# A change to a kernel

A Trainium2 kernel in Tile. Each change is traced through the code before it is run; then its result is given, and at the end why.

## The inputs

The reference program's inputs, by name, type and shape:

~~~text
x: float32 [6250, 64]
src: int32 [200000]
dst: int32 [200000]
edge_attr_64: float32 [200000, 64]
edge_weight1: float32 [200000, 1]
L0_gnn_Wa: float32 [64, 64]
L0_gnn_att_w: float32 [128, 1]
L0_gnn_Wg: float32 [64, 64]
L0_gnn_gate_w: float32 [192, 1]
L1_gnn_eng: float32 [64]
L1_gnn_enb: float32 [64]
L1_gnn_eW1: float32 [64, 256]
L1_gnn_eb1: float32 [256]
L1_gnn_eW2: float32 [256, 64]
L1_gnn_eb2: float32 [64]
L1_gnn_Wq: float32 [3, 64, 64]
L1_gnn_bq: float32 [3, 64]
L1_gnn_Wkn: float32 [3, 64, 64]
L1_gnn_bkn: float32 [3, 64]
L1_gnn_Wke: float32 [3, 64, 64]
L1_gnn_bke: float32 [3, 64]
L1_gnn_Wvn: float32 [3, 64, 64]
L1_gnn_bvn: float32 [3, 64]
L1_gnn_Wve: float32 [3, 64, 64]
L1_gnn_bve: float32 [3, 64]
L1_gnn_Wself: float32 [3, 64, 64]
L1_gnn_bself: float32 [3, 64]
L1_gnn_Wih: float32 [3, 64, 64]
L1_gnn_bih: float32 [3, 64]
L1_gnn_Whh: float32 [3, 64, 64]
L1_gnn_bhh: float32 [3, 64]
L1_gnn_Wout: float32 [3, 64, 64]
L1_gnn_bout: float32 [3, 64]
L1_gnn_n1g: float32 [3, 64]
L1_gnn_n1b: float32 [3, 64]
L1_gnn_n2g: float32 [3, 64]
L1_gnn_n2b: float32 [3, 64]
L1_gnn_mW1: float32 [3, 64, 256]
L1_gnn_mb1: float32 [3, 256]
L1_gnn_mW2: float32 [3, 256, 64]
L1_gnn_mb2: float32 [3, 64]
L1_gnn_ng: float32 [64]
L1_gnn_nb: float32 [64]
~~~

## The kernel

This version passes the check below. Parts that the changes do not touch are left out, as marked.

~~~python
from contextlib import ExitStack
import concourse.bass as bass
import concourse.tile as tile
from concourse import bass_isa, mybir
from concourse.bass import ds
from concourse.masks import make_identity
from concourse._compat import with_exitstack
F32 = mybir.dt.float32
BF = mybir.dt.bfloat16
I32 = mybir.dt.int32
AF = mybir.ActivationFunctionType
ALU = mybir.AluOpType
AX = mybir.AxisListType
P = 128
D = 64
H = 8
HD = D // H
N = 6250
NB = 49
NP = NB * P
E = 200000
EC = 1568
EP = P * EC
EL = E - (P - 1) * EC
TT = 32
IT = EP // (P * TT)
ITF = E // (P * TT)
PL = (E - ITF * P * TT) // TT
RC = 16
K = 8
GB = 7
W0 = 132
W1 = 128
CB = 4
NEG = -3.0e38
SLOPE = 0.01
EPS = 1e-5
CAPS = (50, 45, 43, 41, 40, 40, 39, 38, 38, 37, 37, 36, 36, 36, 35, 35, 35, 34, 34, 34, 33, 33, 33, 32, 32,
        32, 32, 31, 31, 31, 30, 30, 30, 29, 29, 29, 29, 28, 28, 27, 27, 27, 26, 26, 25, 25, 24, 23, 21)
LB = NB - 1
LN = N - LB * P
SPARE = P - LN
ORDER = (1, LB, 0) + tuple(range(2, LB))
CAPE = tuple(c + c % 2 for c in CAPS)
FIRST = tuple(sum(CAPS[:b]) for b in range(NB + 1))
SLOTS = FIRST[NB]
SUB = 4
SW = EC // SUB
R = 16
TOP = 512
V = 72
F0 = 131
FO = 66
CH = 24
GUESS = float(0x5F1FFFF9)
K1, K2 = 0.703952253, 2.38924456
KC = 1.0 / (0.5 * K1 * (1 + 3.2e-7)) ** 2
F16 = mybir.dt.float16
def bcast_rows(ap, n, parts):
    return bass.AP(tensor=ap.tensor, offset=ap.offset, ap=[[0, parts], [1, n]])
def cuts(c, last=False):
    if last:
        k = (c - 6) // 2 * 2
        return [(0, k), (k, c)]
    n = -(-c // CH)
    w = 2 * -(-c // (2 * n))
    return [(k, min(k + w, c)) for k in range(0, c, w)]
@with_exitstack
def gnn_resnorm(ctx: ExitStack, tc: tile.TileContext, ins: dict, out: bass.AP):
    nc = tc.nc
    PSUM = bass.MemoryType.PSUM
    const = ctx.enter_context(tc.tile_pool(name="fconst", bufs=1))
    keep = ctx.enter_context(tc.tile_pool(name="fkeep", bufs=1))
    dram = ctx.enter_context(tc.tile_pool(name="fdram", bufs=1, space=bass.MemoryType.DRAM))
    meta_d = dram.tile([EP, 2], I32, name="meta_d")
    t0_d = dram.tile([NP, F0], F32, name="ft0_d")
    own_d = dram.tile([NP, FO], F32, name="own_d")
    left_i = const.tile([P, SW], I32, name="left_i")
    nc.gpsimd.iota(left_i, pattern=[[-1, SW]], base=TOP, channel_multiplier=0)
    row_i = const.tile([P, 168], I32, name="frow_i")
    nc.gpsimd.iota(row_i, pattern=[[1, 168]], base=0, channel_multiplier=0)
    part_i = const.tile([P, P], I32, name="fpart_i")
    nc.gpsimd.iota(part_i, pattern=[[0, P]], base=0, channel_multiplier=1)
    ident = const.tile([P, P], F32, name="fident")
    make_identity(nc, ident)
    row_f = const.tile([P, P], F32, name="frow_f")
    nc.vector.tensor_copy(row_f, row_i[:, :P])
    norm_c = const.tile([P, 2, 2], F32, name="norm_c")
# ... lines 89 to 91 left out
    ones = const.tile([P, P], F32, name="fones")
    nc.vector.memset(ones, 1.0)
    st_i = keep.tile([P, NB], I32, name="st_i")
    id_i = keep.tile([P, NB], I32, name="id_i")
    off = keep.tile([P, NB], F32, name="off")
    end = keep.tile([P, NB], F32, name="end")
    has = keep.tile([P, NB], F32, name="fhas")
    hash_ = keep.tile([P, NB], F32, name="hash")
    rdeg = keep.tile([P, NB], F32, name="rdeg")
    flag = keep.tile([P, 1], I32, name="flag")
    with tc.tile_pool(name="hd", bufs=1) as hd, tc.tile_pool(name="hd2", bufs=2) as hd2, \
            tc.tile_pool(name="hd_ps", bufs=1, space=PSUM) as hps, tc.tile_pool(name="hd_ps2", bufs=3, space=PSUM) as hps2:
        di = hd.tile([P, EC], I32, name="fdi")
        dnx = hd.tile([P, 1], I32, name="dnx")
        nc.vector.memset(di[96:P, EL:], N)
        nc.vector.memset(dnx, N)
        def load(t, a):
            nc.sync.dma_start(t[0:96, :], a[: 96 * EC].rearrange("(p c) -> p c", c=EC))
            nc.sync.dma_start(t[96 : P - 1, :], a[96 * EC : (P - 1) * EC].rearrange("(p c) -> p c", c=EC))
            nc.sync.dma_start(t[P - 1 : P, :EL], a[(P - 1) * EC :].unsqueeze(0))
# ... lines 112 to 115 left out
        meta = hd.tile([P, EC, 2], I32, name="fmeta")
        with tc.tile_pool(name="fraw", bufs=1) as raw:
            sr = raw.tile([P, EC], I32, name="fsr")
            wr = raw.tile([P, EC], I32, name="fwr")
# ... lines 120 to 126 left out
        wcat = hd.tile([P, 132], F32, name="fwcat")
# ... lines 128 to 133 left out
        av = hd.tile([P, 2, D], F32, name="fav")
        nc.sync.dma_start(av.rearrange("p a d -> p (a d)"), bcast_rows(ins["L0_gnn_att_w"], 2 * D, P))
        xs = hd.tile([P, NB, D], F32, name="xs")
        own = hd.tile([P, NB, FO], F32, name="fown")
# ... lines 138 to 141 left out
        row_h = hd.tile([P, 168], F16, name="frow_h")
        nc.vector.tensor_copy(row_h, row_i)
        part_f = hd.tile([P, P], F32, name="fpart_f")
        nc.vector.tensor_copy(part_f, part_i)
        before = hd.tile([P, P], F32, name="fbefore")
        nc.vector.tensor_tensor(before, part_f, row_f, ALU.is_lt)
        befm_h = hd.tile([P, P], BF, name="befm_h")
        nc.vector.tensor_scalar(befm_h, before, -1.0, None, ALU.add)
        ones_h = hd.tile([P, P], BF, name="ones_h")
        nc.vector.memset(ones_h, 1.0)
        shift = hd.tile([NB, NB], F32, name="shift")
        nc.vector.scalar_tensor_tensor(shift, part_f[:NB, :NB], 1.0, row_f[:NB, :NB], op0=ALU.add, op1=ALU.is_equal)
        vrow = hd.tile([P, V], F16, name="vrow")
        nc.vector.tensor_scalar(vrow, row_f[:, :V], -1.0, float(V - 1), ALU.mult, ALU.add)
        real_i = hd.tile([P, NB], I32, name="real_i")
        nc.gpsimd.iota(real_i, pattern=[[P, NB]], base=0, channel_multiplier=1)
        real = hd.tile([P, NB], F32, name="real")
        nc.vector.tensor_scalar(real, real_i, float(N), None, ALU.is_lt)
        left = hd.tile([P, 1, SW], F32, name="left")
        nc.vector.tensor_copy(left[:, 0, :], left_i)
        nc.vector.memset(left[:, :, 0:1], 0.0)
        capt = hd.tile([P, NB], F32, name="capt")
        limt = hd.tile([P, NB], F32, name="limt")
# ... lines 165 to 175 left out
        spare = hd.tile([P, 2], F32, name="spare")
        nc.vector.tensor_scalar(spare[:, 0:1], part_f[:, 0:1], float(LN), None, ALU.is_ge)
        nc.vector.tensor_scalar(spare[:, 1:2], part_f[:, 0:1], float(LN), None, ALU.is_lt)
        lend = hd.tile([P, P], F32, name="lend")
        nc.vector.scalar_tensor_tensor(lend, part_f, float(LN), row_f, op0=ALU.add, op1=ALU.is_equal)
        step = hd.tile([P, SUB, SW], F32, name="step")
        sf = step.rearrange("p s c -> p (s c)")
        key = hd.tile([P, SUB, SW], F32, name="key")
# ... lines 184 to 186 left out
        nc.vector.scalar_tensor_tensor(key, step, 1.0, left.to_broadcast([P, SUB, SW]), op0=ALU.min, op1=ALU.mult)
        at = hd.tile([P, SUB, R + 1], F32, name="fat")
        nc.vector.memset(at[:, :, 0:1], float(TOP))
        lo_i = hd.tile([P, 2, SUB], I32, name="flo_i")
        nc.vector.tensor_single_scalar(lo_i[:, 0, :], d4[:, :, 0], P - 1, ALU.bitwise_and)
        nc.vector.tensor_single_scalar(lo_i[:, 1, :], d4[:, :, 0], 7, ALU.logical_shift_right)
        lo_h = hd.tile([P, 2, SUB], F16, name="flo_h")
        nc.vector.tensor_scalar(lo_h[:, 0, :], lo_i[:, 0, :], float(R), None, ALU.add)
        nc.vector.tensor_copy(lo_h[:, 1, :], lo_i[:, 1, :])
        ohl = hd.tile([P, SUB, P + 2 * R], F16, name="fohl")
        ohh = hd.tile([P, SUB, NB], F16, name="fohh")
# ... lines 198 to 201 left out
        cnt_h = hd.tile([P, SUB, R], F16, name="cnt_h")
        lw = hd.tile([P, SUB, R, NB], F16, name="flw")
        pd = hps.tile([NB, 512], F32, name="fpd")
# ... lines 205 to 215 left out
        degt = hd.tile([NB, 2 * P], F32, name="degt")
        nc.vector.memset(degt[:, P + R :], 0.0)
        nc.vector.tensor_copy(degt[:, : P + R], pd[:, : P + R])
        pn = hps.tile([P, 512], F32, name="fpn")
        nc.tensor.matmul(pn[:, :NB], degt[:, :P], ident[:NB, :NB], start=True, stop=False)
        nc.tensor.matmul(pn[:, :NB], degt[:, P:], shift, start=False, stop=True)
        deg = hd.tile([P, NB], F32, name="fdeg")
        nc.vector.tensor_tensor(deg, pn[:, :NB], real, ALU.mult)
        dm = hd.tile([P, NB], F16, name="fdm")
        nc.vector.tensor_scalar(dm, deg, float(V - 1), None, ALU.min)
        oh = hd.tile([P, NB, V], BF, name="foh")
        tsb = hd.tile([P, V, NB], F32, name="tsb")
        for c in range(7):
# ... lines 229 to 231 left out
            pt = hps2.tile([P, 512], F32, name="fpt")
            nc.tensor.matmul(pt[:, : 7 * V], ones_h, oh[:, bs, :].rearrange("p b v -> p (b v)"), start=True, stop=True)
            nc.scalar.copy(tsb[:, :, bs], pt[:, : 7 * V].rearrange("p (b v) -> p v b", b=7))
        ssb = hd.tile([P, V, NB], F32, name="ssb")
        tf = tsb.rearrange("p v b -> p (v b)")
        nc.vector.tensor_tensor_scan(ssb.rearrange("p v b -> p (v b)"), tf, tf, 0.0, ALU.add, ALU.max)
        rank = hd.tile([P, NB], F32, name="frank")
        for c in range(7):
            pt = hps2.tile([P, 512], F32, name="fpt")
# ... lines 241 to 244 left out
            sel = hd2.tile([P, 7, V], F32, name="fsel")
            nc.vector.tensor_tensor(sel, pv, oh[:, bs, :], ALU.mult)
            nc.vector.tensor_reduce(rank[:, bs], sel, AX.X, ALU.add)
        tot = hd.tile([NB, 1], F32, name="ftot")
        nc.tensor.matmul(pn[:NB, 128:129], deg, ones[:, 0:1], start=True, stop=True)
        nc.vector.tensor_copy(tot, pn[:NB, 128:129])
        totb = hd.tile([NB, P], F32, name="ftotb")
# ... lines 252 to 254 left out
        st_n = hd.tile([P, NB], I32, name="st_n")
        nc.vector.tensor_copy(st_n, pn[:, 192 : 192 + NB])
        vi = hd.tile([P, 2, NB], I32, name="fvi")
        nc.vector.tensor_single_scalar(vi[:, 0, :], st_n, 9, ALU.logical_shift_right)
        nc.vector.tensor_single_scalar(vi[:, 1, :], st_n, 511, ALU.bitwise_and)
        val = hd.tile([P, NB, 3], F16, name="fval")
        nc.vector.tensor_copy(val[:, :, 0:2], vi.rearrange("p k b -> p b k"))
        nc.vector.tensor_copy(val[:, :, 2], dm)
        rk_i = hd.tile([P, 3, NB], I32, name="rk_i")
        rk_h = hd.tile([P, 2, NB], F16, name="rk_h")
        pi = hps.tile([P, 512], F32, name="fpd")
        for c in range(7):
# ... lines 267 to 271 left out
            rl = hd2.tile([P, 7, P], F16, name="frl")
            nc.vector.tensor_tensor(rl, rk_h[:, 0, bs].unsqueeze(2).to_broadcast([P, 7, P]),
                                    row_h[:, :P].unsqueeze(1).to_broadcast([P, 7, P]), ALU.is_equal)
            rb = hd2.tile([P, 7, NB], F16, name="frb")
            nc.vector.tensor_tensor(rb, rk_h[:, 1, bs].unsqueeze(2).to_broadcast([P, 7, NB]),
                                    row_h[:, :NB].unsqueeze(1).to_broadcast([P, 7, NB]), ALU.is_equal)
            rv = hd2.tile([P, 7, 5, NB], F16, name="frv")
# ... lines 279 to 285 left out
        sv = hd.tile([P, 5, NB], F32, name="fsv")
        nc.vector.tensor_copy(sv.rearrange("p k b -> p (k b)"), pi[:, : 5 * NB])
        st_f = hd.tile([P, 2, NB], F32, name="st_f")
        dcap = hd.tile([P, NB], F32, name="dcap")
# ... lines 290 to 313 left out
        t0 = hd.tile([P, NB, F0], F32, name="ft0")
# ... lines 315 to 318 left out
        for b in range(0, NB, 6):
            nb = min(6, NB - b)
            px = hps.tile([P, 3 * P], F32, name="fpx")
# ... lines 322 to 326 left out
            xt = hd2.tile([P, 3 * P], F32, name="fxt")
            nc.scalar.copy(xt[:r, :w], px[:r, :w])
            for h in range(min(2, nb)):
                r = slice(h * D, (h + 1) * D)
                n = (nb + 1 - h) // 2
                pm = hps.tile([P, 3, 132], F32, name=f"fpm{h}")
# ... lines 333 to 342 left out
        bad = hd.tile([P, 2], F32, name="bad")
        nc.vector.scalar_tensor_tensor(key.rearrange("p s c -> p (s c)"), sf, -1.0, sf, op0=ALU.add, op1=ALU.mult,
                                       accum_out=bad[:, 0:1])
        vio = hd.tile([P, 4], F32, name="vio")
# ... lines 347 to 361 left out
def passes(ctx, tc, ins, out, meta_d, t0_d, own_d, ident, row_f, ones, norm_c, st_i, id_i, off, end, has, hash_, rdeg):
    nc = tc.nc
    PSUM = bass.MemoryType.PSUM
    st = ctx.enter_context(tc.tile_pool(name="st", bufs=1))
    lwp = ctx.enter_context(tc.tile_pool(name="flw", bufs=2))
    dram = ctx.enter_context(tc.tile_pool(name="pdram", bufs=1, space=bass.MemoryType.DRAM))
    tabs = [dram.tile([NP, W1], F32, name=f"tab{i}") for i in range(2)]
    ht_d = [[dram.tile([D + 1, P], F32, name=f"ht{i}_{b}_d") for b in range(NB)] for i in range(2)]
    x1_d = dram.tile([NP, D], F32, name="x1_d")
    ea_d = [dram.tile([P, CAPE[b] // 2 * P], F32, name=f"ea{b}_d") for b in range(NB)]
    x = st.tile([P, NB, D], F32, name="fx")
    q = st.tile([P, NB, D], F32, name="fq")
    idx = st.tile([P, SLOTS], I32, name="fidx")
    am = st.tile([P, SLOTS], F32, name="fam")
    hts = [st.tile([D + 1, P], F32, name=f"fht{i}") for i in range(3)]
# ... lines 377 to 379 left out
    ov0 = st.tile([P, 2 * D + 3], F32, name="ov0")
# ... lines 381 to 383 left out
    ov1 = st.tile([P, D + 2 * H], F32, name="ov1")
    nc.vector.memset(ov1, 0.0)
    nc.vector.memset(ov1[:, D : D + H], NEG)
    def weights(l):
        def g1(nm):
            return ins["L1_gnn_" + nm][l]
        w = {}
        w["wc"] = wc = lwp.tile([D + 1, 5 * D], F32, name="fwc")
        bx = lwp.tile([D + 1, 3 * D], F32, name="fbx")
# ... lines 393 to 401 left out
        w["wkv"] = lwp.tile([P, 2 * D], F32, name="fwkv")
# ... lines 403 to 405 left out
        w["wih"] = lwp.tile([D, D], F32, name="fwih")
        nc.sync.dma_start(w["wih"], g1("Wih"))
        w["wout"] = lwp.tile([D, D], F32, name="fwout")
        nc.sync.dma_start(w["wout"], g1("Wout"))
        w["m1"] = lwp.tile([D, 4 * D], F32, name="fm1")
        nc.sync.dma_start(w["m1"], g1("mW1"))
        w["m2"] = lwp.tile([P, 2, D], F32, name="fm2")
        nc.sync.dma_start(w["m2"], g1("mW2").rearrange("(s k) d -> k s d", k=P))
        w["mb1"] = lwp.tile([P, 2], F32, name="fmb1")
        with nc.allow_non_contiguous_dma(reason="a small bias"):
            nc.sync.dma_start(w["mb1"], g1("mb1").rearrange("(s k) -> k s", k=P))
        w["br"] = lwp.tile([1, 2, D], F32, name="fbr")
        nc.sync.dma_start(w["br"][:, 0, :], g1("bout").unsqueeze(0))
        nc.sync.dma_start(w["br"][:, 1, :], g1("mb2").unsqueeze(0))
        w["nrm"] = lwp.tile([D, 4], F32, name="fnrm")
# ... lines 421 to 423 left out
    def rsqrt(wk, v, n, name):
        y = wk.tile([P, n], F32, name=f"{name}_y")
        t = wk.tile([P, n], F32, name=f"{name}_t")
# ... lines 427 to 436 left out
    def norm(wk, dst, v):
        s6 = wk.tile([P, 6], F32, name="n_s6")
        mv = wk.tile([P, 2], F32, name="n_mv")
        vv = wk.tile([P, 2, 1], F32, name="n_vv")
        nc.vector.bn_stats(s6, v)
        nc.vector.bn_aggr(mv, s6)
        nc.vector.scalar_tensor_tensor(vv.rearrange("p k o -> p (k o)"), norm_c[:, 0], mv[:, 1:2], norm_c[:, 1],
                                       op0=ALU.mult, op1=ALU.add)
        r = rsqrt(wk, vv, 1, "n")
        nc.vector.tensor_scalar(dst, v, mv[:, 0:1], r, ALU.subtract, ALU.mult)
    def flip(wk, tps, v, name, scale=None, shift=None):
        pt = tps.tile([D, P], F32, name="f_tr" if scale is not None else "f_ta")
        nc.tensor.transpose(pt, v, ident)
        t = wk.tile([D, P], F32, name=name)
        if scale is None:
            nc.scalar.copy(t, pt)
        else:
            nc.scalar.activation(t, pt, AF.Identity, bias=shift, scale=scale)
        return t
    def prepare(wk, tps, mps, w, b, tab, hd):
        hn = wk.tile([P, D], F32, name="p_hn")
        norm(wk, hn, x[:, b, :])
        pt = tps.tile([D, P], F32, name="f_tr")
# ... lines 460 to 464 left out
        pm = mps.tile([P, 3 * D], F32, name="p_pm")
        nc.tensor.matmul(pm, ht, w["wc"][:, : 3 * D], start=True, stop=True)
        kv = wk.tile([P, 2 * D], F32, name="p_kv")
# ... lines 468 to 473 left out
    with tc.tile_pool(name="e1", bufs=1) as wp, tc.tile_pool(name="e_g", bufs=5) as gp, \
            tc.tile_pool(name="e_m", bufs=3) as mp, tc.tile_pool(name="e_x", bufs=2) as xp, \
            tc.tile_pool(name="e_w", bufs=2) as wk, tc.tile_pool(name="e_tr", bufs=2, space=PSUM) as tps, \
            tc.tile_pool(name="e_h", bufs=3, space=PSUM) as hps, tc.tile_pool(name="e_e", bufs=2, space=PSUM) as eps2, \
            tc.tile_pool(name="e_p", bufs=1, space=PSUM) as mps:
        w1 = wp.tile([P, 4 * D], F32, name="fw1")
        eg = wp.tile([P, 3], F32, name="feg")
# ... lines 481 to 485 left out
        w2 = wp.tile([P, 2, D], F32, name="fw2")
        nc.sync.dma_start(w2, ins["L1_gnn_eW2"].rearrange("(s k) d -> k s d", k=P))
        b1 = wp.tile([P, 2], F32, name="fb1")
        with nc.allow_non_contiguous_dma(reason="a small bias"):
            nc.sync.dma_start(b1, ins["L1_gnn_eb1"].rearrange("(s k) -> k s", k=P))
        g2 = wp.tile([P, D], F32, name="fg2")
        nc.sync.dma_start(g2, bcast_rows(ins["L0_gnn_gate_w"][D : 2 * D], D, P))
        got = {}
        def meet(b):
            c, ce, f = CAPS[b], CAPE[b], FIRST[b]
            me = mp.tile([P, c, 2], I32, name="me")
            nc.gpsimd.indirect_dma_start(out=me.rearrange("p c k -> p (c k)"), out_offset=None, in_=meta_d[:],
                                         in_offset=bass.IndirectOffsetOnAxis(ap=st_i[:, b : b + 1], axis=0))
            ow = mp.tile([P, FO], F32, name="ow")
            nc.gpsimd.indirect_dma_start(out=ow[:], out_offset=None, in_=own_d[:],
                                         in_offset=bass.IndirectOffsetOnAxis(ap=id_i[:, b : b + 1], axis=0))
            xe = xp.tile([P, ce, D], F32, name="xe")
# ... lines 503 to 505 left out
            vm = mp.tile([P, c], F32, name="vm")
            sw = mp.tile([P, c], F32, name="sw")
            wg = mp.tile([P, c], F32, name="wg")
            si = mp.tile([P, c], I32, name="si")
            s0 = mp.tile([P, 2], F32, name="s0")
# ... lines 511 to 517 left out
            ivm = mp.tile([P, c], F32, name="ivm")
# ... lines 519 to 523 left out
        def fetch(b):
            m = got[b]
            m["g"] = []
            for k0, k1 in cuts(CAPS[b], b == ORDER[-1]):
                g = gp.tile([P, CH, F0], F32, name="g0")
                for k in range(k0, k1):
                    nc.gpsimd.indirect_dma_start(
                        out=g[:, k - k0, :], out_offset=None, in_=t0_d[:],
                        in_offset=bass.IndirectOffsetOnAxis(ap=m["si"][:, k : k + 1], axis=0))
                m["g"].append((k0, k1, g))
        def features(b):
            ce, xe = CAPE[b], got[b]["xe"]
            sm = wk.tile([P, 3, ce], F32, name="f_sm")
# ... lines 537 to 539 left out
            for k0, k1 in cuts(ce):
                sq = wk.tile([P, CH, D], F32, name="f_sq")
# ... lines 542 to 547 left out
            for k0 in range(0, ce, 8):
                n = (min(k0 + 8, ce) - k0) // 2
                w = n * P
                pt = tps.tile([P, 4 * P], F32, name="f_tr")
# ... lines 552 to 554 left out
                xt = wk.tile([P, 4 * P], F32, name="f_xt")
                nc.scalar.activation(xt[:, :w], pt[:, :w], AF.Identity, bias=eg[:, 1:2], scale=eg[:, 0:1])
                pe = eps2.tile([P, 4 * P], F32, name="f_pe")
                hid = [wk.tile([P, 2, 4 * P], F32, name=f"f_hid{h}") for h in range(2)]
                for s in range(2):
                    for h in range(2):
                        r = slice(h * D, (h + 1) * D)
                        ph = hps.tile([P, 4 * P], F32, name="f_ph")
# ... lines 563 to 568 left out
                ea = wk.tile([P, 4 * P], F32, name="ea")
                nc.vector.tensor_scalar(ea[:, :w], pe[:, :w], eg[:, 2:3], None, ALU.add)
                nc.sync.dma_start(ea_d[b][:, k0 // 2 * P : k0 // 2 * P + w], ea[:, :w])
        def absorb(b):
            c, f, m = CAPS[b], FIRST[b], got.pop(b)
            ow, vm, wg = m["ow"], m["vm"], m["wg"]
            sc = wk.tile([P, 2, c], F32, name="a_sc")
            part = wk.tile([P, 4, 2, D], F32, name="a_part")
# ... lines 577 to 589 left out
            acc = wk.tile([P, 2 * D + 3], F32, name="a_acc")
# ... lines 591 to 604 left out
            o4 = wk.tile([P, 5], F32, name="a_o4")
# ... lines 606 to 609 left out
            if b == 0:
                o = ov0[:, 2 * D :]
                f2 = wk.tile([P, 3], F32, name="a_f2")
# ... lines 613 to 621 left out
            gm = wk.tile([P, D], F32, name="a_gm")
# ... lines 623 to 630 left out
            xr = wk.tile([P, D], F32, name="a_xr")
# ... lines 632 to 643 left out
    with tc.tile_pool(name="l1", bufs=1) as fp, tc.tile_pool(name="l_g", bufs=5) as gp, \
            tc.tile_pool(name="l_e", bufs=4) as ep, tc.tile_pool(name="l_w", bufs=2) as wk, \
            tc.tile_pool(name="l_k", bufs=3, space=PSUM) as kps, tc.tile_pool(name="l_tr", bufs=1, space=PSUM) as tps, \
            tc.tile_pool(name="l_m", bufs=3, space=PSUM) as mps:
        gb = fp.tile([P, 2, D], F32, name="fgb")
        nc.sync.dma_start(gb[:, 0, :], bcast_rows(ins["L1_gnn_ng"], D, P))
        nc.sync.dma_start(gb[:, 1, :], bcast_rows(ins["L1_gnn_nb"], D, P))
        for l in range(3):
# ... lines 652 to 655 left out
            def fetch1(b):
                f, gs = FIRST[b], []
                hv = wk.tile([D + 1, P], F32, name="hv", bufs=3)
                nc.sync.dma_start(hv, hd[b][:])
                xv = None
                if l == 2:
                    xv = wk.tile([P, D], F32, name="xv", bufs=3)
                    nc.sync.dma_start(xv, x1_d[b * P : (b + 1) * P])
                for k0, k1 in cuts(CAPS[b], b == ORDER[-1]):
                    ke = k1 + k1 % 2
                    ea = ep.tile([P, CH // 2 * P], F32, name="eal")
                    nc.sync.dma_start(ea[:, : (ke - k0) // 2 * P], ea_d[b][:, k0 // 2 * P : ke // 2 * P])
                    g = gp.tile([P, CH, W1], F32, name="g1")
                    for k in range(k0, k1):
                        nc.gpsimd.indirect_dma_start(
                            out=g[:, k - k0, :], out_offset=None, in_=tab[:],
                            in_offset=bass.IndirectOffsetOnAxis(ap=idx[:, f + k : f + k + 1], axis=0))
                    gs.append((k0, k1, g, ea))
                got[b] = (gs, hv, xv)
            def attend(b):
                c, f = CAPS[b], FIRST[b]
                gs, hv, xv = got.pop(b)
                al = wk.tile([P, c, H], F32, name="b_al")
                for k0, k1, g, ea in gs:
                    for u in range(k0, k1, 8):
                        n = min(u + 8, k1) - u
                        for h in range(min(2, n)):
                            r = slice(h * D, (h + 1) * D)
                            pk = kps.tile([P, 4, W1], F32, name="b_pk")
                            m = (n + 1 - h) // 2
                            for j in range(m):
                                k = (u - k0) // 2 + j
                                nc.tensor.matmul(pk[:, j, :], ea[r, k * P : (k + 1) * P], w["wkv"][r],
                                                 start=True, stop=True)
                            gu = g[:, u - k0 + h : u - k0 + n : 2, :]
                            nc.vector.tensor_add(gu, gu, pk[:, :m])
                    nk = k1 - k0
                    t = wk.tile([P, CH, D], F32, name="b_t")
                    nc.vector.tensor_tensor(t[:, :nk], g[:, :nk, :D], q[:, b, :].unsqueeze(1).to_broadcast([P, nk, D]),
                                            ALU.mult)
                    nc.vector.tensor_reduce(al[:, k0:k1], t[:, :nk].rearrange("p k (h d) -> p k h d", h=H), AX.X, ALU.add)
                nc.vector.tensor_tensor(al, al, am[:, f : f + c].unsqueeze(2).to_broadcast([P, c, H]), ALU.add)
                md = wk.tile([P, 2, H], F32, name="b_md")
                nc.vector.tensor_reduce(md[:, 0], al.rearrange("p k h -> p h k"), AX.X, ALU.max)
                nc.vector.tensor_tensor(al, al, md[:, 0].unsqueeze(1).to_broadcast([P, c, H]), ALU.subtract)
                nc.scalar.activation(al, al, AF.Exp)
                nc.vector.tensor_reduce(md[:, 1], al.rearrange("p k h -> p h k"), AX.X, ALU.add)
                ag = wk.tile([P, 4, D], F32, name="b_ag")
                for i, (k0, k1, g, ea) in enumerate(gs):
                    nk = k1 - k0
                    v = g[:, :nk, D:]
                    vh = v.rearrange("p k (h d) -> p k h d", h=H)
                    nc.vector.tensor_tensor(vh, vh, al[:, k0:k1].unsqueeze(3).to_broadcast([P, nk, H, HD]), ALU.mult)
                    nc.vector.tensor_reduce(ag[:, i, :], v.rearrange("p k d -> p d k"), AX.X, ALU.add)
                for i in range(1, len(gs)):
                    nc.vector.tensor_add(ag[:, 0, :], ag[:, 0, :], ag[:, i, :])
# ... lines 712 to 716 left out
                if b == 0:
                    f2 = wk.tile([P, 3, H], F32, name="b_f2")
# ... lines 719 to 734 left out
                pg = mps.tile([D, 2, P], F32, name="p_pm")
# ... lines 736 to 738 left out
                gt = wk.tile([D, 3, P], F32, name="b_gt")
# ... lines 740 to 743 left out
                po = mps.tile([P, 3 * D], F32, name="p_pm")
# ... lines 745 to 749 left out
                h2 = wk.tile([P, D], F32, name="b_h2")
                norm(wk, h2, xb)
                h2t = flip(wk, tps, h2, "b_h2t", w["nrm"][:, 2:3], w["nrm"][:, 3:4])
                hid = wk.tile([P, 2, P], F32, name="b_hid")
                ph = []
                for s in range(2):
                    ph.append(mps.tile([P, P], F32, name="p_pm"))
# ... lines 757 to 759 left out
                po = mps.tile([P, 3 * D], F32, name="p_pm")
# ... lines 761 to 767 left out
                y = wk.tile([P, 2, D], F32, name="b_y")
# ... lines 769 to 783 left out
def general(ctx: ExitStack, tc: tile.TileContext, ins: dict, out: bass.AP):
    nc = tc.nc
    PSUM = bass.MemoryType.PSUM
    def bcast_rows(ap, n, parts):
        return bass.AP(tensor=ap.tensor, offset=ap.offset, ap=[[0, parts], [1, n]])
    const = ctx.enter_context(tc.tile_pool(name="const", bufs=1))
    state = ctx.enter_context(tc.tile_pool(name="state", bufs=1))
    dram = ctx.enter_context(tc.tile_pool(name="dram", bufs=1, space=bass.MemoryType.DRAM))
    meta_s = dram.tile([EP, 2], I32, name="meta_s")
    attr_s = dram.tile([EP, D], F32, name="attr_s")
    ea_d = dram.tile([IT * P, TT * D], F32, name="ea_d")
    t0_d = dram.tile([NP, W0], F32, name="t0_d")
    t1_d = dram.tile([NP, W1], F32, name="t1_d")
    s0_d = dram.tile([EP + K, W0], F32, name="s0_d")
    s1_d = dram.tile([EP + K, W1], F32, name="s1_d")
    ident = const.tile([P, P], F32, name="ident")
    make_identity(nc, ident)
    ident_h = const.tile([P, P], BF, name="ident_h")
    nc.vector.tensor_copy(ident_h, ident)
    row_i = const.tile([P, P], I32, name="row_i")
    nc.gpsimd.iota(row_i, pattern=[[1, P]], base=0, channel_multiplier=0)
    row_h = const.tile([P, P], BF, name="row_h")
    nc.vector.tensor_copy(row_h, row_i)
    row_f = const.tile([P, P], F32, name="row_f")
    nc.vector.tensor_copy(row_f, row_i)
    part_i = const.tile([P, P], I32, name="part_i")
    nc.gpsimd.iota(part_i, pattern=[[0, P]], base=0, channel_multiplier=1)
    part_f = const.tile([P, P], F32, name="part_f")
    nc.vector.tensor_copy(part_f, part_i)
    before = const.tile([P, P], F32, name="before")
    nc.vector.tensor_tensor(before, part_f, row_f, ALU.is_lt)
    before_h = const.tile([P, P], BF, name="before_h")
    nc.vector.tensor_copy(before_h, before)
    ones = const.tile([P, P], F32, name="ones")
    nc.vector.memset(ones, 1.0)
    eps = const.tile([P, 1], F32, name="eps")
    nc.vector.memset(eps, EPS)
    deg = state.tile([P, NB], F32, name="deg")
    has = state.tile([P, NB], F32, name="has")
    start = state.tile([P, NB], F32, name="start")
    x1 = state.tile([P, NB, D], F32, name="x1")
    steer = state.tile([P, 2], I32, name="steer")
# ... lines 826 to 828 left out
    def layernorm(v, pool, nb, sq_name, affine=None):
        st = pool.tile([P, 2, nb], F32, name=f"{sq_name}_st")
        sq = pool.tile([P, nb, D], F32, name=f"{sq_name}_sq")
# ... lines 832 to 843 left out
    def edge_setup(pool):
        di = pool.tile([P, EC], I32, name="di")
# ... lines 846 to 848 left out
        meta = pool.tile([P, EC, 2], I32, name="meta")
        with tc.tile_pool(name="raw", bufs=1) as raw:
            sr = raw.tile([P, EC], I32, name="sr")
            wr = raw.tile([P, EC], I32, name="wr")
            dn = raw.tile([P, EC], I32, name="dn")
# ... lines 854 to 856 left out
            def load(t, a, shift=0):
                n = a.shape[0]
                for p0, p1 in ((0, 112), (112, 127)):
                    nc.sync.dma_start(
                        t[p0:p1, :], a[p0 * EC + shift : p1 * EC + shift].rearrange("(p c) -> p c", c=EC))
                rest = n - (P - 1) * EC - shift
                nc.sync.dma_start(t[P - 1 : P, :rest], a[(P - 1) * EC + shift :].unsqueeze(0))
# ... lines 864 to 869 left out
            viol = raw.tile([P, EC], F32, name="viol")
            nc.vector.tensor_tensor(viol, di, dn, ALU.is_gt)
            vs = raw.tile([P, 1], F32, name="vs")
            nc.vector.tensor_reduce(vs, viol, AX.X, ALU.max)
            va = raw.tile([P, 1], F32, name="va")
            nc.gpsimd.partition_all_reduce(va, vs, P, bass_isa.ReduceOp.max)
            nc.vector.tensor_copy(steer[:, 0:1], va)
            lo = pool.tile([P, EC], BF, name="lo")
            hi = pool.tile([P, EC], BF, name="hi")
# ... lines 879 to 884 left out
    def one_hots(pool, lo16, hi16, n):
        ohl = pool.tile([P, n, P], BF, name="ohl")
        ohh = pool.tile([P, n, NB], BF, name="ohh")
        nc.vector.tensor_tensor(ohl, lo16.unsqueeze(2).to_broadcast([P, n, P]),
                                row_h.unsqueeze(1).to_broadcast([P, n, P]), ALU.is_equal)
        nc.vector.tensor_tensor(ohh, hi16.unsqueeze(2).to_broadcast([P, n, NB]),
                                row_h[:, :NB].unsqueeze(1).to_broadcast([P, n, NB]), ALU.is_equal)
        return ohl, ohh
    def degrees(lo, hi):
        with tc.tile_pool(name="hist", bufs=2) as hp, tc.tile_pool(name="hist_ps", bufs=1, space=PSUM) as hps:
            pd = hps.tile([P, 512], F32, name="pd")
# ... lines 896 to 901 left out
            pt = hps.tile([P, 512], F32, name="pt")
            nc.tensor.matmul(pt[:NB, 0:1], deg, ones[:, 0:1], start=True, stop=True)
            tot = hp.tile([NB, 1], F32, name="tot")
            nc.vector.tensor_copy(tot, pt[:NB, 0:1])
            totb = hp.tile([NB, P], F32, name="totb")
            nc.vector.tensor_copy(totb, tot.to_broadcast([NB, P]))
            ps = hps.tile([P, 512], F32, name="ps")
# ... lines 909 to 911 left out
            dm = hp.tile([P, 2], F32, name="dm")
            nc.vector.tensor_reduce(dm[:, 0:1], deg, AX.X, ALU.max)
            nc.gpsimd.partition_all_reduce(dm[:, 1:2], dm[:, 0:1], P, bass_isa.ReduceOp.max)
            di = hp.tile([P, 1], I32, name="dmi")
            nc.vector.tensor_scalar(di, dm[:, 1:2], float(K - 1), None, ALU.add)
            nc.vector.tensor_single_scalar(steer[:, 1:2], di, K.bit_length() - 1, ALU.logical_shift_right)
    def sort_edges(meta, lo, hi):
        a = ins["edge_attr_64"]
        with tc.tile_pool(name="sort", bufs=2) as sp, tc.tile_pool(name="sort1", bufs=1) as s1, \
                tc.tile_pool(name="sort_ps", bufs=2, space=PSUM) as sps, \
                tc.tile_pool(name="sort_ps1", bufs=1, space=PSUM) as sps1:
            cnt = s1.tile([P, RC + 1, NB], F32, name="cnt")
            nc.vector.tensor_copy(cnt[:, RC, :], start)
            def step(c, whole):
                lo16 = sp.tile([P, RC], BF, name="lo16")
                hi16 = sp.tile([P, RC], BF, name="hi16")
                me16 = sp.tile([P, RC, 2], I32, name="me16")
                at16 = sp.tile([P, RC, D], F32, name="at16")
# ... lines 930 to 943 left out
                lof = sp.tile([P, RC], F32, name="lof")
                nc.vector.tensor_copy(lof, lo16)
                nc.vector.tensor_copy(cnt[:, 0, :], cnt[:, RC, :])
                posf = sp.tile([P, RC], F32, name="posf")
                pos = sp.tile([P, RC], I32, name="pos")
                for u in range(0, RC, 8):
                    ph = sps1.tile([P, 8, D], F32, name="ph")
# ... lines 951 to 954 left out
                    pg = sps1.tile([P, 8, D], F32, name="pg")
                    for q in range(u, u + 8, 4):
                        pr = sps.tile([P, 4, P], F32, name="pr")
# ... lines 958 to 960 left out
                        oht = sp.tile([P, 4, P], F32, name="oht")
                        nc.vector.tensor_scalar(oht, pr, part_f[:, 0:1], None, ALU.is_equal)
                        eq = sp.tile([P, 4, P], BF, name="eq")
# ... lines 964 to 971 left out
                    sel = sp.tile([P, 8, NB], F32, name="sel")
# ... lines 973 to 984 left out
    def edge_mlp_weights(pool):
        w = {}
        w["w1"] = pool.tile([P, 4 * D], F32, name="ew1")
        w["g"] = pool.tile([P, 1], F32, name="eg")
        w["b"] = pool.tile([P, 1], F32, name="eb")
        w["b2"] = pool.tile([P, 1], F32, name="eb2")
# ... lines 991 to 996 left out
        w["w2"] = pool.tile([P, 2, D], F32, name="ew2")
        nc.sync.dma_start(w["w2"], ins["L1_gnn_eW2"].rearrange("(s k) d -> k s d", k=P))
        w["b1"] = pool.tile([P, 2], F32, name="eb1")
# ... lines 1000 to 1002 left out
    def edge_mlp_compute(w, pool, psum, xe, ea):
        layernorm(xe, pool, TT, "em")
        xv = xe.rearrange("p t d -> p (t d)")
        for q in range(TT // 8):
            pt = psum.tile([P, 4, P], F32, name="em_t")
            for j in range(4):
                nc.tensor.transpose(pt[:, j, :], xv[:, (4 * q + j) * P : (4 * q + j + 1) * P], ident)
            xt = pool.tile([P, 4 * P], F32, name="em_xt")
            nc.vector.tensor_scalar(xt, pt.rearrange("p a b -> p (a b)"), w["g"], w["b"], ALU.mult, ALU.add)
            pe = psum.tile([P, 4 * P], F32, name="em_e")
            for h in range(2):
                r = slice(h * D, (h + 1) * D)
                hid = pool.tile([P, 2, 4 * P], F32, name="em_hid")
                for s in range(2):
                    ph = psum.tile([P, 4 * P], F32, name="em_h")
# ... lines 1018 to 1022 left out
    def edge_mlp(w, rows, full):
        with tc.tile_pool(name="mlp_io", bufs=1) as io, tc.tile_pool(name="mlp", bufs=2) as wk, \
                tc.tile_pool(name="mlp_ps", bufs=2, space=PSUM) as ps:
            def load(pipe, it):
                xe = pipe.intermediate_tile([P, TT, D], F32, name="xe")
                nc.sync.dma_start(xe.rearrange("p t d -> p (t d)"), rows(it, P))
                return xe
            def compute(pipe, it, xe):
                ea = pipe.intermediate_tile([P, TT * D], F32, name="ea")
                edge_mlp_compute(w, wk, ps, xe, ea)
                return ea
            def store(pipe, it, ea):
                nc.sync.dma_start(ea_d[ds(it * P, P), :], ea)
            tc.For_i_pipelined([load, compute, store], 0, full, pool=io, unroll=2)
            if full < IT:
                xe = wk.tile([P, TT, D], F32, name="xl")
                ea = wk.tile([P, TT * D], F32, name="el")
# ... lines 1040 to 1043 left out
    def edge_pass(table, width, rows_out, extra, combine):
        mv = meta_s.rearrange("(i p t) k -> (i p) (t k)", p=P, t=TT)
        ov = rows_out[:EP].rearrange("(i p t) c -> (i p) (t c)", p=P, t=TT)
        with tc.tile_pool(name="ep_io", bufs=1) as io, tc.tile_pool(name="ep_ps", bufs=4, space=PSUM) as ps:
            def load(pipe, it):
                me = pipe.intermediate_tile([P, TT, 2], I32, name="me")
                nc.sync.dma_start(me.rearrange("p t k -> p (t k)"), mv[ds(it * P, P), :])
                return me
            def gather(pipe, it, me):
                g = pipe.intermediate_tile([P, TT, width], F32, name="g")
                for t in range(TT):
                    nc.gpsimd.indirect_dma_start(
                        out=g[:, t, :], out_offset=None, in_=table[:],
                        in_offset=bass.IndirectOffsetOnAxis(ap=me[:, t, 0:1], axis=0))
                wt = pipe.intermediate_tile([P, TT], F32, name="wt")
                nc.gpsimd.tensor_copy(wt, me.bitcast(F32)[:, :, 1])
                return (g, wt, *extra(pipe, it))
            def finish(pipe, it, got):
                g = got[0]
                combine(ps, *got)
                nc.sync.dma_start(ov[ds(it * P, P), :], g.rearrange("p t c -> p (t c)"))
            tc.For_i_pipelined([load, gather, finish], 0, IT, pool=io, unroll=2)
    def node_pass(rows_in, width, rounds, absorb):
        with tc.tile_pool(name="np_s", bufs=1) as s, tc.tile_pool(name="np_g", bufs=2) as gp, \
                tc.tile_pool(name="np_w", bufs=1) as wk:
            pos = s.tile([P, NB], F32, name="np_pos")
            rem = s.tile([P, NB], F32, name="np_rem")
            nc.vector.tensor_copy(pos, start)
            nc.vector.tensor_copy(rem, deg)
            with tc.For_i(0, rounds) as _:
                idx = s.tile([P, NB], I32, name="np_idx")
                nc.vector.tensor_scalar_min(idx, pos, float(EP))
                for b in range(0, NB, GB):
                    g = gp.tile([P, GB, K * width], F32, name="np_rows")
# ... lines 1078 to 1081 left out
                    no = gp.tile([P, GB, K], F32, name="np_no")
# ... lines 1083 to 1087 left out
    def softmax_step(wk, al, m, den, heads):
        mn = wk.tile([P, GB, heads], F32, name="sm_mn")
        nc.vector.tensor_reduce(mn, al.rearrange("p b k h -> p b h k"), AX.X, ALU.max)
        nc.vector.tensor_tensor(mn, mn, m, ALU.max)
        corr = wk.tile([P, GB, heads], F32, name="sm_corr")
# ... lines 1093 to 1097 left out
        sm = wk.tile([P, GB, heads], F32, name="sm_sum")
# ... lines 1099 to 1102 left out
    def transpose_nodes(psum, pool, v, nb, name, scale=None, shift=None):
        pt = psum.tile([D, CB * P], F32, name="tr")
        for j in range(nb):
            nc.tensor.transpose(pt[:, j * P : (j + 1) * P], v[:, j, :], ident)
        t = pool.tile([D + 1, CB * P], F32, name=name)
        nc.gpsimd.memset(t[D : D + 1, :], 1.0)
        if scale is None:
            nc.vector.tensor_copy(t[:D, : nb * P], pt[:, : nb * P])
        else:
            nc.vector.tensor_scalar(t[:D, : nb * P], pt[:, : nb * P], scale, shift, ALU.mult, ALU.add)
        return t
    chunks = [(b, min(CB, NB - b)) for b in range(0, NB, CB)]
    loc0 = state.tile([P, NB, 2], F32, name="loc0")
    with tc.tile_pool(name="w0", bufs=1) as wp, tc.tile_pool(name="n0", bufs=2) as wk, \
            tc.tile_pool(name="n0_ps", bufs=2, space=PSUM) as ps:
        wcat = wp.tile([D, W0], F32, name="wcat")
# ... lines 1119 to 1122 left out
        for i, col in ((0, 128), (1, 130)):
            av = wp.tile([D, D], F32, name=f"av{i}")
# ... lines 1125 to 1127 left out
        for b, nb in chunks:
            xt = transpose_nodes(ps, wk, x1[:, b : b + nb, :], nb, "xt")
            t0 = wk.tile([P, CB, W0], F32, name="t0")
            for j in range(nb):
                pm = ps.tile([P, 512], F32, name="pm")
# ... lines 1133 to 1136 left out
        zr = wp.tile([K, W0], F32, name="zr")
# ... lines 1138 to 1140 left out
    with tc.tile_pool(name="edges", bufs=1) as ep:
# ... lines 1142 to 1148 left out
    def combine0(ps, g, wt):
        nc.vector.tensor_tensor(g[:, :, D:], g[:, :, D:], wt.unsqueeze(2).to_broadcast([P, TT, W0 - D]), ALU.mult)
    edge_pass(t0_d, W0, s0_d, lambda pipe, it: (), combine0)
    with tc.tile_pool(name="l0", bufs=1) as lp:
        m = lp.tile([P, NB, 1], F32, name="m0")
        den = lp.tile([P, NB, 1], F32, name="den0")
        acc = lp.tile([P, NB, D], F32, name="acc0")
        mx = lp.tile([P, NB, D], F32, name="mx0")
        mean = lp.tile([P, NB], F32, name="mean0")
# ... lines 1158 to 1162 left out
        def absorb0(wk, b, g, no):
            bs = slice(b, b + GB)
            nof = no.rearrange("p b k -> p (b k)")
            e = wk.tile([P, GB, K, 1], F32, name="e0")
# ... lines 1167 to 1173 left out
            t = wk.tile([P, GB * K, D], F32, name="t0w")
            r = wk.tile([P, GB, D], F32, name="r0w")
# ... lines 1176 to 1180 left out
            yes = wk.tile([P, GB * K], F32, name="yes0")
            nc.vector.tensor_scalar(yes, nof, -1.0, 1.0, ALU.mult, ALU.add)
            nc.vector.tensor_mul(yes, yes, g[:, :, 129])
            ms = wk.tile([P, GB], F32, name="ms0")
            nc.vector.tensor_reduce(ms, yes.rearrange("p (b k) -> p b k", k=K), AX.X, ALU.add)
            nc.vector.tensor_add(mean[:, bs], mean[:, bs], ms)
            t2 = wk.tile([P, GB * K, D], F32, name="t1w")
            r2 = wk.tile([P, GB, D], F32, name="r1w")
# ... lines 1189 to 1193 left out
        g2 = lp.tile([P, D], F32, name="g2")
        nc.sync.dma_start(g2, bcast_rows(ins["L0_gnn_gate_w"][D : 2 * D], D, P))
        gv = lp.tile([P, NB], F32, name="gv")
        tmp = lp.tile([P, NB], F32, name="tmp0")
# ... lines 1198 to 1214 left out
    x = state.tile([P, NB, D], F32, name="x")
    nc.vector.tensor_copy(x, x1)
    for l in range(3):
        def g1(nm):
            return ins["L1_gnn_" + nm][l]
        lw = tc.alloc_tile_pool(name=f"lw{l}", bufs=1)
        q = lw.tile([P, NB, D], F32, name="q")
        hs = lw.tile([P, NB, 2 * D], F32, name="hs")
        wc = lw.tile([D + 1, 5 * D], F32, name="wc")
# ... lines 1224 to 1226 left out
        bx = lw.tile([D + 1, 3 * D], F32, name="bx")
# ... lines 1228 to 1231 left out
        wkv = lw.tile([P, 2 * D], F32, name="wkv")
# ... lines 1233 to 1235 left out
        wih = lw.tile([D, D], F32, name="wih")
        nc.sync.dma_start(wih, g1("Wih"))
        wout = lw.tile([D + 1, D], F32, name="wout")
        nc.sync.dma_start(wout[:D], g1("Wout"))
        nc.sync.dma_start(wout[D : D + 1], g1("bout").unsqueeze(0))
        m1 = lw.tile([D, 4 * D], F32, name="m1")
        nc.sync.dma_start(m1, g1("mW1"))
        m2 = lw.tile([P, 2, D], F32, name="m2")
        nc.sync.dma_start(m2, g1("mW2").rearrange("(s k) d -> k s d", k=P))
        mb1 = lw.tile([P, 2], F32, name="mb1")
        with nc.allow_non_contiguous_dma(reason="a small bias"):
            nc.sync.dma_start(mb1, g1("mb1").rearrange("(s k) -> k s", k=P))
        mb2 = lw.tile([1, D], F32, name="mb2")
        nc.sync.dma_start(mb2, g1("mb2").unsqueeze(0))
        nrm = lw.tile([D, 4], F32, name="nrm")
        for i, nm in enumerate(("n1g", "n1b", "n2g", "n2b")):
            nc.sync.dma_start(nrm[:, i : i + 1], g1(nm).unsqueeze(1))
        with tc.tile_pool(name="na", bufs=2) as wk, tc.tile_pool(name="na1", bufs=1) as w1p, \
                tc.tile_pool(name="na_ps", bufs=2, space=PSUM) as ps:
            hn = w1p.tile([P, NB, D], F32, name="hn")
            nc.vector.tensor_copy(hn, x)
            layernorm(hn, w1p, NB, "ln1")
            for b, nb in chunks:
                ht = transpose_nodes(ps, wk, hn[:, b : b + nb, :], nb, "ht", nrm[:, 0:1], nrm[:, 1:2])
                kv = wk.tile([P, CB, W1], F32, name="kv")
                for j in range(nb):
                    pm = ps.tile([P, 512], F32, name="pm")
# ... lines 1263 to 1267 left out
        def extra(pipe, it):
            ea = pipe.intermediate_tile([P, TT * D], F32, name="ea1")
            nc.sync.dma_start(ea, ea_d[ds(it * P, P), :])
            return (ea,)
        def combine1(ps, g, wt, ea):
            gh = g.rearrange("p (j h) c -> p h j c", h=2)
            for u in range(0, TT // 2, 4):
                for h in range(2):
                    r = slice(h * D, (h + 1) * D)
                    pk = ps.tile([P, 4, W1], F32, name="pk")
                    for j in range(4):
                        nc.tensor.matmul(pk[:, j, :], ea[r, (u + j) * P : (u + j + 1) * P], wkv[r, :],
                                         start=True, stop=True)
                    nc.vector.tensor_add(gh[:, h, u : u + 4, :], gh[:, h, u : u + 4, :], pk)
        edge_pass(t1_d, W1, s1_d, extra, combine1)
        m = lw.tile([P, NB, H], F32, name="m1s")
        den = lw.tile([P, NB, H], F32, name="den1")
        acc = lw.tile([P, NB, D], F32, name="acc1")
# ... lines 1286 to 1288 left out
        def absorb1(wk, b, g, no):
            bs = slice(b, b + GB)
            t = wk.tile([P, GB * K, D], F32, name="t1w")
# ... lines 1292 to 1294 left out
            al = wk.tile([P, GB, K, H], F32, name="al1")
# ... lines 1296 to 1300 left out
            t2 = wk.tile([P, GB * K, D], F32, name="t2w")
            r = wk.tile([P, GB, D], F32, name="r1w")
# ... lines 1303 to 1315 left out
        with tc.tile_pool(name="nu", bufs=2) as wk, tc.tile_pool(name="nu_ps", bufs=2, space=PSUM) as ps:
            for b, nb in chunks:
                bs = slice(b, b + nb)
                at = transpose_nodes(ps, wk, acc[:, bs, :], nb, "at")
                pg = ps.tile([P, CB, D], F32, name="pg")
                for j in range(nb):
                    nc.tensor.matmul(pg[:, j, :], at[:D, j * P : (j + 1) * P], wih, start=True, stop=True)
                gt = wk.tile([P, CB, D], F32, name="gt")
                up = wk.tile([P, CB, D], F32, name="up")
# ... lines 1325 to 1330 left out
                po = ps.tile([P, CB, D], F32, name="pg")
# ... lines 1332 to 1334 left out
                h2 = wk.tile([P, CB, D], F32, name="h2")
# ... lines 1336 to 1338 left out
                hid = wk.tile([P, 2, CB * P], F32, name="hid")
                for s in range(2):
                    ph = ps.tile([P, CB * P], F32, name="ph")
# ... lines 1342 to 1344 left out
                po = ps.tile([P, CB, D], F32, name="pg")
# ... lines 1346 to 1352 left out
    with tc.tile_pool(name="fin", bufs=1) as fp:
        gb = fp.tile([P, 2, D], F32, name="gb")
# ... lines 1355 to 1361 left out
_INS = ['x', 'src', 'dst', 'edge_attr_64', 'edge_weight1', 'L0_gnn_Wa', 'L0_gnn_att_w', 'L0_gnn_Wg', 'L0_gnn_gate_w'] + [
# ... lines 1363 to 1366 left out
_OUTS = [((N, D), 'float32')]
def kernel(**inputs):
# ... lines 1369 to 1375 left out
    for name in _INS:
        a = _np.ascontiguousarray(inputs[name])
        arrays[f"in_{name}_dram"] = a
        args[name] = nc.dram_tensor(f"in_{name}_dram", a.shape, _mybir.dt.from_np(a.dtype), kind="ExternalInput").ap()
    outs = []
    for i, (shape, dtype) in enumerate(_OUTS):
        dt = _mybir.dt.from_np(_np.dtype(dtype))
        outs.append(nc.dram_tensor(f"out_{i}_dram", shape, dt, kind="ExternalOutput").ap())
# ... lines 1384 to 1389 left out
~~~

## The check

Each version is built for the chip and then run in the instruction-level simulator with its race detector on. The run must end, and the outputs must be finite and agree with the reference within bounds. A version can fail by a data race, a semaphore race, a deadlock, NaN or inf, wrong values, a read of memory that it has not written, or a refusal by the build. The simulator fills memory that was never written with NaN and refuses most reads of bytes that still belong to an earlier tile. Tile gives a tile its slot at its first write; tiles of one tag take their slots in the order in which the code first writes them, while other ready work may be reordered; a deadlock over slots is found when the kernel is built.

## Change 1, to the kernel above

~~~diff
--- before.py
+++ after.py
@@ -644,7 +644,7 @@
     with tc.tile_pool(name="l1", bufs=1) as fp, tc.tile_pool(name="l_g", bufs=5) as gp, \
             tc.tile_pool(name="l_e", bufs=4) as ep, tc.tile_pool(name="l_w", bufs=2) as wk, \
             tc.tile_pool(name="l_k", bufs=3, space=PSUM) as kps, tc.tile_pool(name="l_tr", bufs=1, space=PSUM) as tps, \
-            tc.tile_pool(name="l_m", bufs=3, space=PSUM) as mps:
+            tc.tile_pool(name="l_m", bufs=2, space=PSUM) as mps, tc.tile_pool(name="l_a", bufs=1, space=PSUM) as aps:
         gb = fp.tile([P, 2, D], F32, name="fgb")
         nc.sync.dma_start(gb[:, 0, :], bcast_rows(ins["L1_gnn_ng"], D, P))
         nc.sync.dma_start(gb[:, 1, :], bcast_rows(ins["L1_gnn_nb"], D, P))
@@ -677,35 +677,35 @@
                 gs, hv, xv = got.pop(b)
                 al = wk.tile([P, c, H], F32, name="b_al")
                 for k0, k1, g, ea in gs:
-                    for u in range(k0, k1, 8):
-                        n = min(u + 8, k1) - u
-                        for h in range(min(2, n)):
-                            r = slice(h * D, (h + 1) * D)
-                            pk = kps.tile([P, 4, W1], F32, name="b_pk")
-                            m = (n + 1 - h) // 2
-                            for j in range(m):
-                                k = (u - k0) // 2 + j
-                                nc.tensor.matmul(pk[:, j, :], ea[r, k * P : (k + 1) * P], w["wkv"][r],
-                                                 start=True, stop=True)
-                            gu = g[:, u - k0 + h : u - k0 + n : 2, :]
-                            nc.vector.tensor_add(gu, gu, pk[:, :m])
                     nk = k1 - k0
                     t = wk.tile([P, CH, D], F32, name="b_t")
-                    nc.vector.tensor_tensor(t[:, :nk], g[:, :nk, :D], q[:, b, :].unsqueeze(1).to_broadcast([P, nk, D]),
-                                            ALU.mult)
+                    for u in range(k0, k1, 4):
+                        n = min(u + 4, k1) - u
+                        pk = kps.tile([P, 4, W1], F32, name="b_pk")
+                        for j in range(n):
+                            k = u - k0 + j
+                            r = slice(k % 2 * D, (k % 2 + 1) * D)
+                            nc.tensor.matmul(pk[:, j, :], ea[r, k // 2 * P : (k // 2 + 1) * P], w["wkv"][r],
+                                             start=True, stop=True)
+                        us = slice(u - k0, u - k0 + n)
+                        nc.vector.tensor_add(pk[:, :n], g[:, us, :], pk[:, :n])
+                        nc.scalar.copy(g[:, us, D:], pk[:, :n, D:])
+                        nc.vector.tensor_tensor(t[:, us], pk[:, :n, :D], q[:, b, :].unsqueeze(1).to_broadcast([P, n, D]),
+                                                ALU.mult)
                     nc.vector.tensor_reduce(al[:, k0:k1], t[:, :nk].rearrange("p k (h d) -> p k h d", h=H), AX.X, ALU.add)
                 nc.vector.tensor_tensor(al, al, am[:, f : f + c].unsqueeze(2).to_broadcast([P, c, H]), ALU.add)
                 md = wk.tile([P, 2, H], F32, name="b_md")
                 nc.vector.tensor_reduce(md[:, 0], al.rearrange("p k h -> p h k"), AX.X, ALU.max)
                 nc.vector.tensor_tensor(al, al, md[:, 0].unsqueeze(1).to_broadcast([P, c, H]), ALU.subtract)
-                nc.scalar.activation(al, al, AF.Exp)
-                nc.vector.tensor_reduce(md[:, 1], al.rearrange("p k h -> p h k"), AX.X, ALU.add)
+                ex = aps.tile([P, c, H], F32, name="b_ex")
+                nc.scalar.activation(ex, al, AF.Exp)
+                nc.vector.tensor_reduce(md[:, 1], ex.rearrange("p k h -> p h k"), AX.X, ALU.add)
                 ag = wk.tile([P, 4, D], F32, name="b_ag")
                 for i, (k0, k1, g, ea) in enumerate(gs):
                     nk = k1 - k0
                     v = g[:, :nk, D:]
                     vh = v.rearrange("p k (h d) -> p k h d", h=H)
-                    nc.vector.tensor_tensor(vh, vh, al[:, k0:k1].unsqueeze(3).to_broadcast([P, nk, H, HD]), ALU.mult)
+                    nc.vector.tensor_tensor(vh, vh, ex[:, k0:k1].unsqueeze(3).to_broadcast([P, nk, H, HD]), ALU.mult)
                     nc.vector.tensor_reduce(ag[:, i, :], v.rearrange("p k d -> p d k"), AX.X, ALU.add)
                 for i in range(1, len(gs)):
                     nc.vector.tensor_add(ag[:, 0, :], ag[:, 0, :], ag[:, i, :])
~~~

### Trace

1. The diff, hunk by hunk.
- Hunk 1: PSUM pool `l_m` (tag `p_pm`) goes from 3 to 2 bufs; a new PSUM pool `l_a`, bufs=1, is added.
- Hunk 2a: the loop over `u` steps by 4, not 8; the loop over `h` is gone; one `b_pk` tile now takes matmuls from both halves of `ea` and `wkv`.
- Hunk 2b: `g + pk` is written into `pk` (PSUM); ScalarE copies `pk[:, :n, D:]` into `g`; `t` is formed from `pk[:, :n, :D]`.
- Hunk 2c: Exp writes a new PSUM tile `b_ex` [P, c, H]; the sum and the multiply of `vh` read `ex`.

2. PSUM banks. Does the total fit 8?
- `b_pk`: 4 × 128 × 4 B = 2048 B, one bank, × 3 = 3.
- `l_tr`, bufs=1: `flip` and `prepare` use `f_tr`; `f_ta` appears when `flip` has no scale. At most 2 banks.
- `p_pm`: largest printed shape [D, 2, P], 1024 B, one bank. Before × 3, now × 2.
- `b_ex`: largest c = 50, 50 × 8 × 4 = 1600 B, one bank × 1.
- Before: 3 + 2 + 3 = 8. After: 3 + 2 + 2 + 1 = 8. One bank is given up and one taken, so the space holds.

3. Can two `p_pm` slots deadlock? The order in `attend` is `pg`, `po`, `ph[0]`, `ph[1]`, `po`, and `prepare` adds `pm`. `ph[0]` and `ph[1]` are held in a list, so two can be live together, which is the new limit. The second `po` needs one of them released; the activations that drain `ph` into `hid` and the matmuls into `po` are in lines 757 to 767, left out. The first `po` must be released before `ph[1]`; `h2` is normed from `xb` ahead of `ph`, but the reader of `po` is in lines 745 to 749, also left out. The printed lines show no third tile held, and no verdict rests here.

4. Indices, by hand. For b = 0: c = 50, `cuts(50)`: n = 3, w = 2 × 9 = 18, pieces (0,18), (18,36), (36,50).
- Piece (0,18), u = 0: n = 4, k = 0..3, `r` = 0:64, 64:128, 0:64, 64:128, columns k // 2 = 0, 0, 1, 1.
- u = 8: k = 8..11, columns 4, 4, 5, 5. u = 16: n = 2, k = 16, 17, column 8. `fetch1` loads `(ke - k0) // 2 * P` = 9 column blocks, 0..8.
- Piece (36,50): nk = 14, last u = 48, n = 2, k = 12, 13, column 6 of 7 loaded.
- Odd case b = 1: c = 45, n = 2, w = 24, pieces (0,24), (24,45). ke = 46, 11 blocks. Last u = 44, n = 1, k = 20, `r` = 0:64, column 10, inside the load.
- Old mapping: slot u − k0 + h + 2j used half h and column (u − k0) // 2 + j, that is half k % 2 and column k // 2, as u − k0 was even. The new lines pair the same rows and columns with each slot.

5. Dataflow. `nc.vector.tensor_add(pk[:, :n], g[:, us, :], pk[:, :n])` has one PSUM input and an fp32 PSUM output, legal on VectorE. Columns `:n` were all written by matmuls. `g[:, us, D:]` gets the summed values, which `v = g[:, :nk, D:]` reads later; `g[:, :, :D]` keeps the unsummed keys and has no printed reader afterwards. The slices `us` cover 0..nk, so `t[:, :nk]` is whole before the reduce. The next use of a slot has `start=True` on every matmul, so each overwrites whatever VectorE left there.

6. ScalarE copy and VectorE multiply on `pk`. Both read one bank, at disjoint columns. The Trainium skill, "PSUM — Partial Sum Buffer", states that two engines on one bank × quadrant collide even read against read. Both accesses are to one tile, and Tile serializes same-bank pairs of two engines within a tile. That orders the copy after the add and the multiply against the copy.

7. `b_ex`. `nc.scalar.activation(ex, al, AF.Exp)` writes all [P, c, H] in fp32, within one bank. The reduce and the `vh` multiply each take `ex` as their only PSUM input. With one slot, the next block's Exp waits for these VectorE readers, which depend on nothing later in the code. `al` now keeps the pre-Exp values; whether lines 712 to 734 read `al` cannot be seen, and the printed lines have no such read.

8. The matmuls, neighbours on TensorE. Each has K = 64. For j = 0 both operands, `ea[0:64, ...]` and `w["wkv"][0:64]`, start at partition 0; for j = 1 they start at partition 64. The Trainium skill, "TensorE: Matmul & The Clock Gate", states that the row tile comes from the operands' start partition and that matmuls in distinct row groups run concurrently, starting a few ns apart. So j = 0 is row tile 0 and j = 1 is row tile 64.

9. Where do those two write? M = 128, so each covers all four quadrants. `pk[:, 0, :]` is bytes 0..511 and `pk[:, 1, :]` bytes 512..1023 of the same 2 KiB bank. The Trainium skill, "PSUM — Partial Sum Buffer", states that different row tiles may not access one bank at once, that software must synchronize them, and that such writes raised the collision error from 4 fp32 columns up; here there are 128.

10. Is there a wait between j = 0 and j = 1? The removed block allocated `pk` inside `for h in range(min(2, n))`, so each half had its own tile and bank, and one tile saw one row tile only; `combine1` and `fpm{h}` are built that way too. That separation went with the `h` loop. Between two TensorE instructions Tile gives queue order only. The two matmuls write disjoint bytes, read SBUF data already loaded, and have no instruction of another engine between them. In-order start and end does not stop them overlapping. The first group of the first block, `ORDER[0]` = 1, piece (0,24), u = 0, n = 4, already alternates 0, 64, 0, 64 in one bank, as does every group with n ≥ 2.

11. Weighing. Banks, indices, operand legality and first writes close in steps 2 and 4 to 7. The `p_pm` deadlock of step 3 would come first, at the build, but no printed line shows it. The unordered pair of steps 8 to 10 is present on every schedule, from the first `attend` of layer 0. The forecast is a PSUM bank conflict between row tiles on `b_pk`, reported as a data race.

Verdict before the run: it fails with a data race (chance of passing: 14 in 100).

### Result

The version failed with a data race.

~~~text
PsumBankConflict: PSUM bank conflict (core 0): PE WRITE(b_pk_18804) and the earlier PE WRITE(b_pk_18804) both use PSUM bank 0, partitions 0-31, and nothing orders them: the earlier instruction is PE instruction #3020 and engine PE is only synchronized with PE instructions through #3018. PSUM collision: two Tensor Engine matmuls from different row tiles (stationary operands at SBUF partitions 0 and 64, tiling mode 64x128) write the same PSUM bank quadrant (partitions 0-127 and 0-127) without ordering. The PE array runs different row tiles of one tiling mode concurrently; on trn2 this is NRT error 1004 (PSUM_COLLISION) at 4 or more fp32 columns per matmul and silently wrong sums at 1-2 columns.
Prior Instruction I-18805 :  PE Matmult wait:S[DMASW0_49]>=3488 out=[dt.float32@b_pk_18804_set:[[512, 128], [1, 128]]] in=[dt.float32@fwkv_999_set:[[128, 64], [1, 128]], dt.float32@eal_18593_set:[[1536, 64], [1, 128]]] start_tensor_calc=True stop_tensor_calc=True tile_size=(64, 128) tile_position=(0, 0) 
Current Instruction I-18806 :  PE Matmult out=[dt.float32@b_pk_18804_set+128:[[512, 128], [1, 128]]] in=[dt.float32@fwkv_999_set+8192:[[128, 64], [1, 128]], dt.float32@eal_18593_set+98304:[[1536, 64], [1, 128]]] start_tensor_calc=True stop_tensor_calc=True tile_size=(64, 128) tile_position=(64, 0) 
~~~

## Trying a fix

Steps 8 to 10 found this fault: PE writes I-18805 and I-18806 are j = 0 and j = 1 at stationary partitions 0 and 64, both into b_pk_18804, bank 0. Each half needs its own `pk`; queue order would stay insufficient.

~~~diff
--- before.py
+++ after.py
@@ -680,17 +680,19 @@
                     nk = k1 - k0
                     t = wk.tile([P, CH, D], F32, name="b_t")
-                    for u in range(k0, k1, 4):
-                        n = min(u + 4, k1) - u
-                        pk = kps.tile([P, 4, W1], F32, name="b_pk")
-                        for j in range(n):
-                            k = u - k0 + j
-                            r = slice(k % 2 * D, (k % 2 + 1) * D)
-                            nc.tensor.matmul(pk[:, j, :], ea[r, k // 2 * P : (k // 2 + 1) * P], w["wkv"][r],
-                                             start=True, stop=True)
-                        us = slice(u - k0, u - k0 + n)
-                        nc.vector.tensor_add(pk[:, :n], g[:, us, :], pk[:, :n])
-                        nc.scalar.copy(g[:, us, D:], pk[:, :n, D:])
-                        nc.vector.tensor_tensor(t[:, us], pk[:, :n, :D], q[:, b, :].unsqueeze(1).to_broadcast([P, n, D]),
-                                                ALU.mult)
+                    for u in range(k0, k1, 8):
+                        n = min(u + 8, k1) - u
+                        for h in range(min(2, n)):
+                            r = slice(h * D, (h + 1) * D)
+                            pk = kps.tile([P, 4, W1], F32, name="b_pk")
+                            m = (n + 1 - h) // 2
+                            for j in range(m):
+                                k = (u - k0) // 2 + j
+                                nc.tensor.matmul(pk[:, j, :], ea[r, k * P : (k + 1) * P], w["wkv"][r],
+                                                 start=True, stop=True)
+                            us = slice(u - k0 + h, u - k0 + n, 2)
+                            nc.vector.tensor_add(pk[:, :m], g[:, us, :], pk[:, :m])
+                            nc.scalar.copy(g[:, us, D:], pk[:, :m, D:])
+                            nc.vector.tensor_tensor(t[:, us], pk[:, :m, :D],
+                                                    q[:, b, :].unsqueeze(1).to_broadcast([P, m, D]), ALU.mult)
                     nc.vector.tensor_reduce(al[:, k0:k1], t[:, :nk].rearrange("p k (h d) -> p k h d", h=H), AX.X, ALU.add)
                 nc.vector.tensor_tensor(al, al, am[:, f : f + c].unsqueeze(2).to_broadcast([P, c, H]), ALU.add)
~~~

Each `pk` now receives one row tile, and a reused slot waits for its readers. The strided `us` slices cover every slot once, including odd pieces. PSUM stays at 8 banks, and the first version already passed the build. The remaining risk is a fault the conflict hid: the in-place PSUM add, the two readers of `pk`, or a left-out read of `al`. The printed lines point to none, so passing is likely. Chance of passing: 90 in 100.

The patched version passed the check.

The run confirms that with one row tile per `pk` the bank conflict is gone, and that the build and the values hold; the patched version was not run on a chip. The patch cures the fault. It gives up the merged loop with contiguous slots of the change, and keeps the sum in PSUM, the ScalarE copy, `t` formed from `pk`, and `b_ex`. No other printed place shows the slip.

## Why change 1 failed

The rule that decides the case is in the Trainium skill, "PSUM — Partial Sum Buffer": matmuls of different row tiles can run concurrently, and may not write one bank together unless software orders them. Disjoint columns do not help.

The original kernel also used both row tiles, but allocated `pk` inside `for h in range(min(2, n))` with `r` fixed, so each tile saw one row tile only.

At 128 columns per matmul a chip would be harmed too, by the skill's measurements; this kernel on a chip is not run.

The trace in hindsight. Steps 8 to 10 decided it, and they hold. Step 3 rested on left-out lines; its doubt is settled, since the build went through with two `p_pm` slots and the patched version keeps them. Step 2's count of two `l_tr` banks assumed an unprinted use of `f_ta`; the space held. Step 7's doubt about a left-out read of `al` closes in the simulator, as the patched version keeps `b_ex`. The message does not name the block. Its offsets into `eal`, 0 and 98304 = 64 × 1536, place the two matmuls at the first columns of a piece, in partitions 0 and 64.

To carry over. When a rewrite merges matmuls whose operands start at different partitions (here 0 and 64, K = 64) into one loop, check which bank and quadrants each writes. Matmuls from different row tiles of one tiling mode that write the same bank and quadrant need an ordering stronger than queue order, or separate PSUM tiles, one for each row tile; disjoint columns of the bank do not keep them apart.
